# A change to a kernel

A Trainium2 kernel in raw Bass. Each change is traced through the code before it is run; then its result is given, and at the end why.

## The inputs

From the reference program:

~~~python
kernel_name = 'mk_decoder_postln_d1_seqx_r8_e80d7c'
~~~

The reference program's inputs, by name, type and shape:

~~~text
x: float32 [8, 256, 128]
ctx_1024: float32 [8, 256, 128]
L0_attn_ln_scale: float32 [128]
L0_attn_ln_bias: float32 [128]
L0_attn_qkv_kernel: float32 [128, 3, 1024]
L0_attn_out_kernel: float32 [1024, 128]
L0_xattn_Wq: float32 [128, 128]
L0_xattn_Wk: float32 [128, 128]
L0_xattn_Wv: float32 [128, 128]
L0_xattn_gru_wih: float32 [384, 128]
L0_xattn_gru_whh: float32 [384, 128]
L0_xattn_gru_bih: float32 [384]
L0_xattn_gru_bhh: float32 [384]
L0_xattn_slot_norm_w: float32 [128]
L0_xattn_input_norm_w: float32 [128]
L0_ffn_w_g: float32 [128, 8]
L0_ffn_c_fc: float32 [8, 128, 512]
L0_ffn_c_proj: float32 [8, 512, 128]
~~~

## The kernel

This version passes the check below. Parts that the changes do not touch are left out, as marked.

~~~python
from contextlib import ExitStack
import concourse.bass as bass
from concourse import mybir
F32 = mybir.dt.float32
BF16 = mybir.dt.bfloat16
I32 = mybir.dt.int32
U32 = mybir.dt.uint32
ALU = mybir.AluOpType
ACT = mybir.ActivationFunctionType
AX = mybir.AxisListType
P = 128
B8 = 8
S, B, D = 8, 256, 128
N = S * B
T = N // P
H, DH = 16, 64
HP = H // 2
SG = 4
GL = T // SG
QB = 32
ITERS = 3
E, TOPK, F = 8, 2, 512
CAP = int(TOPK * 1.25 * N / E)
CAP += CAP % 2
CT = CAP // P
NT = E * CT
FC = F // P
NOWHERE = 1 << 20
OFF = -1.0e30
NEG_INF = -1.0e9
LN_EPS, RMS_EPS, SUM_EPS, OUT_EPS = 1e-6, 1e-6, 1e-6, 1e-5
def build(nc, x, ctx_in, ln_scale, ln_bias, qkv_w, out_w, Wq, Wk, Wv, wih, whh, bih, bhh,
          slot_w, input_w, w_g, c_fc, c_proj, out):
    with ExitStack() as ctx:
        def sb(name, shape, dt=F32):
            return ctx.enter_context(nc.sbuf_tensor(name, shape, dt))
        def sem(name):
            return ctx.enter_context(nc.semaphore(name))
        ps = ctx.enter_context(nc.psum_tensor("ps", [P, 8, 512], F32))
        xg = sb("xg", [P, T, D])
        ctx_t = sb("ctx_t", [P, T, D])
        wqkv = sb("wqkv", [P, 3 * H * DH])
        wo = sb("wo", [P, HP, D])
# ... lines 44 to 49 left out
        full_mask = sb("full_mask", [P, P])
        mask = sb("mask", [P, QB])
        ones_b = sb("ones_b", [P, P], BF16)
        before = sb("before", [P, P], BF16)
# ... lines 54 to 56 left out
        mv = sb("mv", [P, T, 2])
        var = sb("var", [P, T])
        rs = sb("rs", [P, T])
        rt = sb("rt", [P, T])
        xn = sb("xn", [P, GL, D])
        lnT = sb("lnT", [P, GL * P])
        pool_a = sb("pool_a", [P, HP * 512])
        pool_k = sb("pool_k", [P, HP * GL * 2 * P])
# ... lines 65 to 67 left out
        kz = pool_k[:, :].rearrange("p (h g z n) -> p h g z n", h=HP, g=GL, z=2)
# ... lines 69 to 75 left out
        ctxT = sb("ctxT", [P, HP, P])
# ... lines 77 to 97 left out
        def carve(pool, n):
            at[0] += n
            assert at[0] <= pool.shape[1], at[0]
            return pool[:, at[0] - n:at[0]]
# ... lines 102 to 157 left out
        slot_i = sb("slot_i", [P, TOPK * T], I32)
        x2_rows = nc.dram_tensor("x2_rows", [N, D], F32, kind="Internal").ap()
        results = nc.dram_tensor("results", [TOPK * N, D], F32, kind="Internal").ap()
        ld_x, ld_ctx, ld_w, ld_wo, ld_vec = (sem(n) for n in ("ld_x", "ld_ctx", "ld_w", "ld_wo", "ld_vec"))
        consts = sem("consts")
        zeroed = sem("zeroed")
        dve_link = sem("dve_link")
        xn_ready = sem("xn_ready")
        b0_full, b0_free = sem("b0_full"), sem("b0_free")
        b1_full, b1_free_dve, b1_free_act = sem("b1_full"), sem("b1_free_dve"), sem("b1_free_act")
        s_full0, s_full1, s_free0, s_free1 = sem("s_full0"), sem("s_full1"), sem("s_free0"), sem("s_free1")
        shifted, exped, probs, spread = sem("shifted"), sem("exped"), sem("probs"), sem("spread")
        pv0, pv1, ctx0, ctx1 = sem("pv0"), sem("pv1"), sem("ctx0"), sem("ctx1")
        ld_small, ld_bias, ld_in = sem("ld_small"), sem("ld_bias"), sem("ld_in")
# ... lines 172 to 193 left out
        stored = sem("stored")
        block = ctx.enter_context(nc.Block())
        B0_ITEMS = 1 + HP + GL
        B1_ITEMS = HP + GL + GL
        def b0_item(sg, k):
            return B0_ITEMS * sg + k
        def b1_item(sg, first, k):
            if first:
                return k if k <= HP else k - 2
            return B1_ITEMS * sg - 2 + k
        def wait(eng, s, value):
            if not (isinstance(value, int) and value <= 0):
                eng.wait_ge(s, value)
        BLOCKS = ITERS * B8
        @block.sync
        def _(sp):
            for s in range(S):
                sp.dma_start(xg[s:s + 8 * 15 + 1:8, :, :], x[s].rearrange("(g l) c -> l g c", l=16)).then_inc(ld_x, 16)
            sp.dma_start(wqkv[:, :], qkv_w.rearrange("c t k -> c (t k)")).then_inc(ld_w, 16)
            sp.dma_start(wo[:, :, :], out_w.rearrange("(h k) c -> k h c", k=P)).then_inc(ld_wo, 16)
            sp.dma_start(ctx_t[:, :, :], ctx_in.rearrange("s (t p) c -> p (s t) c", p=P)).then_inc(ld_ctx, 16)
            sp.wait_ge(zeroed, 3)
            for a in range(TOPK * N // (P * 8)):
                sp.dma_start(results[a * P * 8:(a + 1) * P * 8, :].rearrange("(p j) c -> p j c", j=8),
                             zeros[:, :].rearrange("p (j c) -> p j c", j=8)).then_inc(r_zeroed, 16)
            def load_weights(e, r, reuse):
                if reuse:
                    sp.wait_ge(pr_full, e - 1)
                sp.dma_start(cfc[:, r, :], c_fc[e]).then_inc(ld_we[r], 16)
                sp.dma_start(cpr[:, r, :, :], c_proj[e].rearrange("(f p) d -> p f d", p=P)).then_inc(ld_we[r], 16)
            load_weights(0, 0, False)
            load_weights(1, 1, False)
            for half in range(2):
                sp.wait_ge(x2_ready, 2 * half + 2)
                sp.dma_start(x2_rows[half * N // 2:(half + 1) * N // 2, :].rearrange("(t p) c -> p t c", p=P),
                             x2[:, half * T // 2:(half + 1) * T // 2, :]).then_inc(x2_stored, 16)
            for e in range(2, E):
                load_weights(e, e % 2, True)
            for r in range(2):
                sp.wait_ge(returned[r], 16 * NT // 2)
            for q in range(4):
                for k in range(TOPK):
                    sp.dma_start(part[k][:, 4 * q:4 * q + 4, :],
                                 results[k * N + q * 512:k * N + (q + 1) * 512, :].rearrange("(t p) c -> p t c", p=P)
                                 ).then_inc(ld_part[q], 16)
            out_t = out.rearrange("s (t p) c -> p (s t) c", p=P)
            for q in range(4):
                sp.wait_ge(y_ready, q + 1)
                sp.dma_start(out_t[:, 4 * q:4 * q + 4, :], h[:, 4 * q:4 * q + 4, :]).then_inc(stored, 16)
            sp.wait_ge(stored, 64)
        @block.gpsimd
        def _(pool):
            pool.memset(ident[:, :], 0.0).then_inc(consts, 1)
            pool.memset(full_mask[:, :], 0.0).then_inc(consts, 1)
            pool.wait_ge(consts, 2)
            pool.affine_select(out=ident[:, :], in_=ident[:, :], compare_op=ALU.not_equal, fill=1.0,
# ... lines 250 to 253 left out
            cols = full_mask[:, :].rearrange("p (a s) -> p a s", s=S)
            pool.affine_select(out=cols, in_=cols, compare_op=ALU.is_ge, fill=OFF,
                               base=S - 1, pattern=[[S, P // S], [0, S]], channel_multiplier=-1).then_inc(consts, 1)
            pool.memset(pool_k[:, :], 0.0).then_inc(zeroed, 1)
            pool.memset(pool_p[:, :], 0.0).then_inc(zeroed, 1)
            pool.memset(zeros[:, :], 0.0).then_inc(zeroed, 1)
            pool.memset(ones_b[:, :], 1.0).then_inc(consts, 1)
            pool.memset(before[:, :], 1.0).then_inc(consts, 1)
# ... lines 262 to 290 left out
            def send_back(e, r):
                pool.wait_ge(eo_ready, e + 1)
                for j in range(CT):
                    c = e * CT + j
                    pool.indirect_dma_start(results[:, :], bass.IndirectOffsetOnAxis(t_dst[:, c:c + 1], 0),
                                            eo[:, r, j, :], None, bounds_check=TOPK * N - 1, oob_is_err=False
                                            ).then_inc(returned[r], 16)
# ... lines 298 to 306 left out
                send_back(e, e % 2)
        @block.tensor
        def _(pe):
            def free_b0(item):
                if not (isinstance(item, int) and item == 0):
                    pe.wait_ge(b0_free, item)
            def free_b1(sg, first, k):
                item = b1_item(sg, first, k)
                if not (isinstance(item, int) and item == 0):
                    pe.wait_ge(b1_free_dve, item)
                if k <= HP and not (isinstance(sg, int) and sg == SG):
                    keys = HP * sg + k
                    if not (isinstance(keys, int) and keys == 0):
                        pe.wait_ge(b1_free_act, keys)
            def project(sg, first):
                pe.wait_ge(xn_ready, sg + 1)
                free_b0(b0_item(sg, 0))
                for g in range(GL):
                    last = pe.transpose(ps[:, 0, g * P:(g + 1) * P], xn[:, g, :], ident[:, :])
                last.then_inc(b0_full, 1)
                pe.wait_ge(b0_free, b0_item(sg, 1))
                for hp in range(HP):
                    free_b0(b0_item(sg, 1 + hp))
                    pe.matmul(ps[:, 0, :], wqkv[:, hp * P:(hp + 1) * P], lnT[:, :], start=True, stop=True
                              ).then_inc(b0_full, 1)
                    free_b1(sg, first, hp)
                    pe.matmul(ps[:, 1, :], wqkv[:, (HP + hp) * P:(HP + hp + 1) * P], lnT[:, :],
                              start=True, stop=True).then_inc(b1_full, 1)
            def values(sg, first):
                for g in range(GL):
                    for half in range(2):
                        if half == 0:
                            free_b0(b0_item(sg, 1 + HP + g))
                        else:
                            free_b1(sg, first, HP + 2 + g)
                        pe.matmul(ps[:, half, :], lnT[:, g * P:(g + 1) * P],
                                  wqkv[:, 2 * H * DH + half * 512:2 * H * DH + (half + 1) * 512],
                                  start=True, stop=True).then_inc(b1_full if half else b0_full, 1)
            def scores(sg, first, g):
                n = GL * sg + g
                if g == 0:
                    pe.wait_ge(b0_free, b0_item(sg, 1 + HP))
                    pe.wait_ge(b1_free_dve, b1_item(sg, first, HP))
                    pe.wait_ge(b1_free_act, HP * sg + HP)
                for half in range(2):
                    if not (first and g == 0):
                        pe.wait_ge(s_free1 if half else s_free0, n)
                    for k in range(4):
                        hp = 4 * half + k
                        last = pe.matmul(ps[:, 2 + 2 * half + k // 2, (k % 2) * 256:(k % 2) * 256 + 256],
                                         qT[:, hp, g * P:(g + 1) * P],
                                         kz[:, hp, g, :, :].rearrange("p z n -> p (z n)"), start=True, stop=True)
                    last.then_inc(s_full1 if half else s_full0, 1)
            def weigh(sg, g, first):
                n = GL * sg + g
                pe.wait_ge(spread, n + 1)
                pe.wait_ge(b0_free, b0_item(sg, 2 + HP + g))
                pe.wait_ge(b1_free_dve, b1_item(sg, first, HP + 3 + g))
                for half in range(2):
                    if not (first and g == 0):
                        pe.wait_ge(ctx1 if half else ctx0, n)
                    for hd in range(8 * half, 8 * half + 8):
                        lo = (hd % 2) * DH
                        last = pe.matmul(ps[lo:lo + DH, 6 + half, (hd // 2 % 4) * P:(hd // 2 % 4 + 1) * P],
                                         v[:, g, hd * DH:(hd + 1) * DH], pbd[:, g % 2, hd, :],
                                         start=True, stop=True)
                    last.then_inc(pv1 if half else pv0, 1)
            def output(body_sg, first, k, n):
                pe.wait_ge(ctx0, n + 1)
                pe.wait_ge(ctx1, n + 1)
                free_b1(body_sg, first, k)
                for hp in range(HP):
                    last = pe.matmul(ps[:, 1, 0:P], ctxT[:, hp, :], wo[:, hp, :], start=(hp == 0), stop=(hp == HP - 1))
                last.then_inc(b1_full, 1)
            def supergroup(sg, first):
                project(sg, first)
                if not first:
                    weigh(sg - 1, 2, False)
                scores(sg, first, 0)
                if not first:
                    output(sg, first, HP, GL * sg - 2)
                    weigh(sg - 1, 3, False)
                scores(sg, first, 1)
                if not first:
                    output(sg, first, HP + 1, GL * sg - 1)
                values(sg, first)
                weigh(sg, 0, first)
                scores(sg, first, 2)
                output(sg, first, HP + 2 + GL, GL * sg)
                weigh(sg, 1, first)
                scores(sg, first, 3)
                output(sg, first, HP + 3 + GL, GL * sg + 1)
            pe.wait_ge(consts, 5)
            pe.wait_ge(ld_small, 16 * 5)
            pe.matmul(ps[:, 2, 0:P], w_nat[:, 1, :], w_nat[:, 0, :], start=True, stop=True)
            for k in range(2, 5):
                pe.transpose(ps[:, 2, (k - 1) * P:k * P], w_nat[:, k, :], ident[:, :])
            for k in range(5, 9):
                last = pe.transpose(ps[:, 3, (k - 5) * P:(k - 4) * P], w_nat[:, k, :], ident[:, :])
            last.then_inc(turned_w, 1)
            pe.wait_ge(w_done_dve, 4)
            pe.wait_ge(ld_w, 16)
            pe.wait_ge(zeroed, 3)
            pe.wait_ge(ld_wo, 16)
            supergroup(0, True)
            with pe.Fori(1, SG) as sg:
                supergroup(sg, False)
            weigh(SG - 1, 2, False)
            output(SG, False, 0, GL * SG - 2)
            weigh(SG - 1, 3, False)
            output(SG, False, 1, GL * SG - 1)
            for q in range(4):
                pe.wait_ge(c_scaled, q + 1)
                for k in range(4):
# ... lines 421 to 432 left out
            for q in range(4):
                pe.wait_ge(x1_ready, q + 1)
                if q > 1:
                    pe.wait_ge(v_free, q - 1)
                if q == 1:
                    pe.wait_ge(b1_free_dve, b1_item(SG, False, 2))
                bank = (0, 1, 2, 3)[q]
                for k in range(4):
                    last = pe.transpose(ps[:, bank, k * P:(k + 1) * P], xg[:, 4 * q + k, :], ident[:, :])
# ... lines 442 to 575 left out
        def _(dve):
            links = [0]
            def link(ins, base=None):
                links[0] += 1
                ins.then_inc(dve_link, 1)
                dve.wait_ge(dve_link, links[0] if base is None else base + links[0])
            def rsqrt(base, a, y, t):
                link(dve.tensor_scalar(t.bitcast(I32), a.bitcast(I32), 1, None, ALU.logical_shift_right), base)
                link(dve.tensor_scalar(y.bitcast(I32), t.bitcast(I32), -1.0, float(0x5F3759DF), ALU.mult, ALU.add), base)
                for _ in range(3):
                    link(dve.tensor_tensor(t, y, y, ALU.mult), base)
                    link(dve.scalar_tensor_tensor(t, t, -0.5, a, ALU.mult, ALU.mult), base)
                    link(dve.scalar_tensor_tensor(y, t, 1.5, y, ALU.add, ALU.mult), base)
            def stats(g0, g1, src, eps):
                for g in range(g0, g1):
                    last = dve.bn_stats(st[:, g, :], src[:, g, :])
                link(last)
                for g in range(g0, g1):
                    last = dve.bn_aggr(mv[:, g, :], st[:, g, :])
                link(last)
                link(dve.tensor_scalar(var[:, g0:g1], mv[:, g0:g1, 1], eps, None, ALU.add))
                rsqrt(None, var[:, g0:g1], rs[:, g0:g1], rt[:, g0:g1])
            def normalise_in(sg, first):
                if not first:
                    dve.wait_ge(b0_full, b0_item(sg, 0) - B0_ITEMS + 1)
                for g in range(GL):
                    last = dve.tensor_scalar(xn[:, g, :], xg[:, GL * sg + g, :], mv[:, GL * sg + g, 0:1],
                                             rs[:, bass.ds(GL * sg + g, 1)] if not isinstance(sg, int) else rs[:, GL * sg + g:GL * sg + g + 1],
                                             ALU.subtract, ALU.mult)
                last.then_inc(xn_ready, 1)
            def key_low(sg, first, hp):
                dve.wait_ge(b1_full, b1_item(sg, first, hp) + 1)
                dve.tensor_copy(kz[0:DH, hp, :, 0, :], ps[0:DH, 1, :].rearrange("p (g n) -> p g n", g=GL)
                                ).then_inc(b1_free_dve, 1)
            def value_high(sg, first, g):
                dve.wait_ge(b1_full, b1_item(sg, first, HP + 2 + g) + 1)
                dve.tensor_copy(v[:, g, 512:1024], ps[:, 1, :]).then_inc(b1_free_dve, 1)
            def diagonal(n, g, base):
                dve.wait_ge(s_full0, n + 1)
                src = ps[:, 2:4, :].rearrange("p b (h k) -> p (b h) k", h=4)
                for q in range(4):
                    r = slice(QB * q, QB * q + QB)
                    last = dve.tensor_tensor(sc[r, g % 2, 0:8, :], src[r, :, QB * q:QB * q + QB],
                                             mask[r, :].unsqueeze(1).to_broadcast([QB, 8, QB]), ALU.add)
                last.then_inc(s_free0, 1)
            def shift(n, g, base):
                dve.wait_ge(s_free1, n + 1)
                hi = sc[:, g % 2, 8:16, :]
                link(dve.tensor_tensor(hi, hi, mask[:, :].unsqueeze(1).to_broadcast([P, 8, QB]), ALU.add), base)
                link(dve.tensor_reduce(mx[:, :], sc[:, g % 2, :, :], AX.X, ALU.max), base)
                dve.tensor_tensor(sc[:, g % 2, :, :], sc[:, g % 2, :, :],
                                  mx[:, :].unsqueeze(2).to_broadcast([P, H, QB]), ALU.subtract).then_inc(shifted, 1)
            def divide(n, g, base, reuse):
                dve.wait_ge(exped, n + 1)
                link(dve.tensor_reduce(sm[:, :], pc[:, g % 2, :, :], AX.X, ALU.add), base)
                link(dve.reciprocal(sm[:, :], sm[:, :]), base)
                link(dve.tensor_tensor(pc[:, g % 2, :, :], pc[:, g % 2, :, :],
                                       sm[:, :].unsqueeze(2).to_broadcast([P, H, QB]), ALU.mult), base)
                if reuse:
                    dve.wait_ge(spread, n - 1)
                dve.transpose(pt[:, g % 2, :, :].rearrange("p h k -> p (h k)"),
                              pc[:, g % 2, :, :].rearrange("p h k -> p (h k)")).then_inc(probs, 1)
            def context_high(n):
                dve.wait_ge(pv1, n + 1)
                dve.tensor_copy(ctxT[:, 4:8, :], ps[:, 7, :].rearrange("p (h n) -> p h n", h=4)).then_inc(ctx1, 1)
            def residual(body_sg, first, k, n):
                dve.wait_ge(b1_full, b1_item(body_sg, first, k) + 1)
                row = xg[:, n, :]
                dve.tensor_tensor(row, row, ps[:, 1, 0:P], ALU.add).then_inc(b1_free_dve, 1)
                dve.wait_ge(b1_free_dve, b1_item(body_sg, first, k) + 1)
                dve.bn_stats(st[:, n, :], row)
            def supergroup(sg, first, base):
                normalise_in(sg, first)
                if not first:
                    divide(GL * sg - 1, 3, base, True)
                for hp in range(HP):
                    key_low(sg, first, hp)
                if not first:
                    context_high(GL * sg - 2)
                diagonal(GL * sg, 0, base)
                shift(GL * sg, 0, base)
                if not first:
                    residual(sg, first, HP, GL * sg - 2)
                    context_high(GL * sg - 1)
                divide(GL * sg, 0, base, not first)
                diagonal(GL * sg + 1, 1, base)
                shift(GL * sg + 1, 1, base)
                if not first:
                    residual(sg, first, HP + 1, GL * sg - 1)
                for g in range(GL):
                    value_high(sg, first, g)
                    if g == 1:
                        divide(GL * sg + 1, 1, base, not first)
                if first:
                    stats(GL, T, xg, LN_EPS)
                    dve.wait_ge(ld_ctx, 16)
                for g in range(GL):
                    dve.bn_stats(c_st[:, GL * sg + g, :], ctx_t[:, GL * sg + g, :])
                context_high(GL * sg)
                diagonal(GL * sg + 2, 2, base)
                shift(GL * sg + 2, 2, base)
                residual(sg, first, HP + 2 + GL, GL * sg)
                divide(GL * sg + 2, 2, base, True)
                context_high(GL * sg + 1)
                diagonal(GL * sg + 3, 3, base)
                shift(GL * sg + 3, 3, base)
                residual(sg, first, HP + 3 + GL, GL * sg + 1)
            dve.wait_ge(consts, 5)
            dve.wait_ge(ld_small, 16 * 5)
            dve.wait_ge(ld_in, 32)
            dve.wait_ge(turned_w, 1)
            for dst, src, sc1 in ((w_kq[:, :], ps[:, 2, 0:P], lnv[:, 3:4]), (w_v[:, :], ps[:, 2, P:2 * P], lnv[:, 3:4])):
                dve.tensor_scalar(dst, src, sc1, None, ALU.mult).then_inc(w_done_dve, 1)
            dve.tensor_copy(w_ih[:, D:3 * D], ps[:, 2, 2 * P:4 * P])
            dve.tensor_copy(w_ih[:, 0:D], ps[:, 3, 0:P]).then_inc(w_done_dve, 1)
            dve.tensor_copy(w_hh[:, :], ps[:, 3, P:4 * P]).then_inc(w_done_dve, 1)
            for q in range(4):
                last = dve.tensor_copy(mask[QB * q:QB * q + QB, :], full_mask[QB * q:QB * q + QB, QB * q:QB * q + QB])
            link(last)
            dve.wait_ge(ld_x, 16 * S)
            dve.wait_ge(zeroed, 3)
            stats(0, GL, xg, LN_EPS)
            supergroup(0, True, None)
            done = links[0]
            PER = 5 * GL
            with dve.Fori(1, SG) as sg:
                supergroup(sg, False, sg * PER - PER)
                assert links[0] - done == PER, links[0] - done
            links[0] = done + PER * (SG - 1)
            divide(T - 1, 3, None, True)
            context_high(T - 2)
            residual(SG, False, 0, T - 2)
            context_high(T - 1)
            residual(SG, False, 1, T - 1)
            for g in range(T):
                last = dve.bn_aggr(c_mv[:, g, :], c_st[:, g, :])
            link(last)
# ... lines 713 to 742 left out
            def squares(b):
                for t in (2 * b, 2 * b + 1):
                    last = dve.tensor_tensor_reduce(sq_out[:, t % 2 * D:t % 2 * D + D], h[:, t, :], h[:, t, :], 1.0, 0.0, ALU.mult, ALU.add,
                                                    sq[:, t:t + 1])
                return last
            def slot_scale(t0, t1, base):
                link(dve.tensor_scalar(var[:, t0:t1], sq[:, t0:t1], 1.0 / D, RMS_EPS, ALU.mult, ALU.add), base)
                rsqrt(base, var[:, t0:t1], r_h[:, t0:t1], rt[:, t0:t1])
# ... lines 751 to 813 left out
            PER_IT = 8 * (2 + 2 + 1 + 1 + 1) + 2 * 12
# ... lines 815 to 845 left out
            QN = TOPK * T
# ... lines 847 to 895 left out
            def take_batch(e, r):
                dve.wait_ge(xeT_full, e + 1)
                src = ps[:, 0:2, :].rearrange("p b n -> p (b n)")[:, 0:CAP]
                dve.tensor_copy(xeT[:, r, :], src).then_inc(xeT_free, 1)
# ... lines 900 to 930 left out
        def _(act):
            def turned(sg):
                act.wait_ge(b0_full, b0_item(sg, 0) + 1)
                act.activation(lnT[:, :], ps[:, 0, :], ACT.Identity, bias=lnv[:, 1:2], scale=lnv[:, 0:1]
                               ).then_inc(b0_free, 1)
            def query(sg, hp):
                act.wait_ge(b0_full, b0_item(sg, 1 + hp) + 1)
                act.activation(qT[:, hp, :], ps[:, 0, :], ACT.Copy).then_inc(b0_free, 1)
            def key_high(sg, first, hp):
                act.wait_ge(b1_full, b1_item(sg, first, hp) + 1)
                act.activation(kz[DH:P, hp, :, 1, :], ps[DH:P, 1, :].rearrange("p (g n) -> p g n", g=GL), ACT.Copy
                               ).then_inc(b1_free_act, 1)
            def value_low(sg, g):
                act.wait_ge(b0_full, b0_item(sg, 1 + HP + g) + 1)
                act.activation(v[:, g, 0:512], ps[:, 0, :], ACT.Copy).then_inc(b0_free, 1)
            def diagonal(n, g, reuse):
                act.wait_ge(s_full1, n + 1)
                if reuse:
                    act.wait_ge(shifted, n - 1)
                src = ps[:, 4:6, :].rearrange("p b (h k) -> p (b h) k", h=4)
                for q in range(4):
                    r = slice(QB * q, QB * q + QB)
                    last = act.activation(sc[r, g % 2, 8:16, :], src[r, :, QB * q:QB * q + QB], ACT.Copy)
                last.then_inc(s_free1, 1)
            def exponent(n, g, reuse):
                act.wait_ge(shifted, n + 1)
                if reuse:
                    act.wait_ge(probs, n - 1)
                act.activation(pc[:, g % 2, :, :], sc[:, g % 2, :, :], ACT.Exp, scale=float(DH) ** -0.5
                               ).then_inc(exped, 1)
            def expand(n, g, reuse):
                act.wait_ge(probs, n + 1)
                if reuse:
                    act.wait_ge(pv1, n - 1)
                for q in range(4):
                    r = slice(QB * q, QB * q + QB)
                    last = act.activation(pbd[r, g % 2, :, QB * q:QB * q + QB], pt[r, g % 2, :, :], ACT.Copy)
                last.then_inc(spread, 1)
            def context_low(n):
                act.wait_ge(pv0, n + 1)
                act.activation(ctxT[:, 0:4, :], ps[:, 6, :].rearrange("p (h n) -> p h n", h=4), ACT.Copy
                               ).then_inc(ctx0, 1)
            def supergroup(sg, first):
                turned(sg)
                for hp in range(HP):
                    query(sg, hp)
                    key_high(sg, first, hp)
                    if hp == 1 and not first:
                        expand(GL * sg - 1, 3, True)
                if not first:
                    context_low(GL * sg - 2)
                diagonal(GL * sg, 0, not first)
                exponent(GL * sg, 0, not first)
                if not first:
                    context_low(GL * sg - 1)
                expand(GL * sg, 0, not first)
                diagonal(GL * sg + 1, 1, not first)
                exponent(GL * sg + 1, 1, not first)
                for g in range(GL):
                    value_low(sg, g)
                    if g == 1:
                        expand(GL * sg + 1, 1, not first)
                context_low(GL * sg)
                diagonal(GL * sg + 2, 2, True)
                exponent(GL * sg + 2, 2, True)
                expand(GL * sg + 2, 2, True)
                context_low(GL * sg + 1)
                diagonal(GL * sg + 3, 3, True)
                exponent(GL * sg + 3, 3, True)
            act.dma_start(lnv[:, 0:1], ln_scale.rearrange("(p a) -> p a", a=1)).then_inc(ld_vec, 16)
            act.dma_start(lnv[:, 1:2], ln_bias.rearrange("(p a) -> p a", a=1)).then_inc(ld_vec, 16)
            act.dma_start(lnv[:, 2:3], slot_w.rearrange("(p a) -> p a", a=1)).then_inc(ld_in, 16)
            act.dma_start(lnv[:, 3:4], input_w.rearrange("(p a) -> p a", a=1)).then_inc(ld_in, 16)
            for k, w in enumerate((Wq, Wk, Wv)):
                act.dma_start(w_nat[:, k, :], w).then_inc(ld_small, 16)
            act.dma_start(w_nat[:, 3:6, :], wih.rearrange("(g p) c -> p g c", p=P)).then_inc(ld_small, 16)
            act.dma_start(w_nat[:, 6:9, :], whh.rearrange("(g p) c -> p g c", p=P)).then_inc(ld_small, 16)
            for k in range(3):
                act.dma_start(b_rows[k:k + 1, 0, :], bih.rearrange("(a n) -> a n", a=1)).then_inc(ld_bias, 16)
                act.dma_start(b_rows[k:k + 1, 1, :], bhh.rearrange("(a n) -> a n", a=1)).then_inc(ld_bias, 16)
            act.dma_start(wg[:, :], w_g).then_inc(ld_bias, 16)
            act.wait_ge(ld_vec, 32)
            act.wait_ge(zeroed, 3)
            supergroup(0, True)
            with act.Fori(1, SG) as sg:
                supergroup(sg, False)
            expand(T - 1, 3, True)
            context_low(T - 2)
            context_low(T - 1)
# ... lines 1020 to 1040 left out
            def keep_turned(n, b):
                act.wait_ge(t12_full, n + 1)
                act.activation(snh[:, b % 4, :], ps[:, 0, :], ACT.Copy).then_inc(snh_ready, 1)
# ... lines 1044 to 1051 left out
            def keep_updates(n, b):
                act.wait_ge(t3_full, n + 1)
                act.activation(updT[:, b % 2, :], ps[:, 3, 0:256], ACT.Copy).then_inc(updT_ready, 1)
# ... lines 1055 to 1059 left out
            def new_tanh(n, b):
                act.wait_ge(npre_ready, n + 1)
                act.activation(new[:, b % 2, :, :], new[:, b % 2, :, :], ACT.Tanh).then_inc(new_ready, 1)
# ... lines 1063 to 1092 left out
            def experts(pair):
                for r in range(2):
                    gelu(pair, r, 2 * pair + r)
# ... lines 1096 to 1098 left out
_INS = ['x', 'ctx_1024', 'L0_attn_ln_scale', 'L0_attn_ln_bias', 'L0_attn_qkv_kernel', 'L0_attn_out_kernel',
# ... lines 1100 to 1102 left out
def kernel(**inputs):
# ... lines 1104 to 1108 left out
    for name in _INS:
        a = np.ascontiguousarray(inputs[name])
        arrays[f"in_{name}"] = a
        args.append(nc.dram_tensor(f"in_{name}", a.shape, mybir.dt.from_np(a.dtype), kind="ExternalInput").ap())
    args.append(nc.dram_tensor("out", (S, B, D), F32, kind="ExternalOutput").ap())
# ... lines 1114 to 1117 left out
~~~

## The check

Each version is built for the chip and then run in the instruction-level simulator with its race detector on. The run must end, and the outputs must be finite and agree with the reference within bounds. A version can fail by a data race, a semaphore race, a deadlock, NaN or inf, wrong values, a read of memory that it has not written, or a refusal by the build. The simulator fills memory that was never written with NaN and refuses most reads of bytes that still belong to an earlier tile.

## Change 1, to the kernel above

~~~diff
--- before.py
+++ after.py
@@ -158,13 +158,14 @@
         slot_i = sb("slot_i", [P, TOPK * T], I32)
         x2_rows = nc.dram_tensor("x2_rows", [N, D], F32, kind="Internal").ap()
         results = nc.dram_tensor("results", [TOPK * N, D], F32, kind="Internal").ap()
-        ld_x, ld_ctx, ld_w, ld_wo, ld_vec = (sem(n) for n in ("ld_x", "ld_ctx", "ld_w", "ld_wo", "ld_vec"))
+        ld_x, ld_x_rest, ld_ctx, ld_w, ld_wo, ld_vec = (sem(n) for n in ("ld_x", "ld_x_rest", "ld_ctx", "ld_w", "ld_wo", "ld_vec"))
         consts = sem("consts")
         zeroed = sem("zeroed")
         dve_link = sem("dve_link")
         xn_ready = sem("xn_ready")
         b0_full, b0_free = sem("b0_full"), sem("b0_free")
         b1_full, b1_free_dve, b1_free_act = sem("b1_full"), sem("b1_free_dve"), sem("b1_free_act")
+        o_full, o_free = sem("o_full"), sem("o_free")
         s_full0, s_full1, s_free0, s_free1 = sem("s_full0"), sem("s_full1"), sem("s_free0"), sem("s_free1")
         shifted, exped, probs, spread = sem("shifted"), sem("exped"), sem("probs"), sem("spread")
         pv0, pv1, ctx0, ctx1 = sem("pv0"), sem("pv1"), sem("ctx0"), sem("ctx1")
@@ -194,25 +195,27 @@
         stored = sem("stored")
         block = ctx.enter_context(nc.Block())
         B0_ITEMS = 1 + HP + GL
-        B1_ITEMS = HP + GL + GL
+        B1_ITEMS = HP + GL
         def b0_item(sg, k):
             return B0_ITEMS * sg + k
-        def b1_item(sg, first, k):
-            if first:
-                return k if k <= HP else k - 2
-            return B1_ITEMS * sg - 2 + k
+        def b1_item(sg, k):
+            return B1_ITEMS * sg + k
         def wait(eng, s, value):
             if not (isinstance(value, int) and value <= 0):
                 eng.wait_ge(s, value)
         BLOCKS = ITERS * B8
         @block.sync
         def _(sp):
-            for s in range(S):
-                sp.dma_start(xg[s:s + 8 * 15 + 1:8, :, :], x[s].rearrange("(g l) c -> l g c", l=16)).then_inc(ld_x, 16)
+            def load_tokens(g0, g1, loaded):
+                for g in range(g0, g1):
+                    sp.dma_start(xg[:, g, :], x[:, g * 16:(g + 1) * 16, :].rearrange("s l c -> l s c")
+                                 ).then_inc(loaded, 16)
+            load_tokens(0, GL, ld_x)
             sp.dma_start(wqkv[:, :], qkv_w.rearrange("c t k -> c (t k)")).then_inc(ld_w, 16)
+            load_tokens(GL, T, ld_x_rest)
             sp.dma_start(wo[:, :, :], out_w.rearrange("(h k) c -> k h c", k=P)).then_inc(ld_wo, 16)
             sp.dma_start(ctx_t[:, :, :], ctx_in.rearrange("s (t p) c -> p (s t) c", p=P)).then_inc(ld_ctx, 16)
-            sp.wait_ge(zeroed, 3)
+            sp.wait_ge(zeroed, 4)
             for a in range(TOPK * N // (P * 8)):
                 sp.dma_start(results[a * P * 8:(a + 1) * P * 8, :].rearrange("(p j) c -> p j c", j=8),
                              zeros[:, :].rearrange("p (j c) -> p j c", j=8)).then_inc(r_zeroed, 16)
@@ -254,7 +257,7 @@
             cols = full_mask[:, :].rearrange("p (a s) -> p a s", s=S)
             pool.affine_select(out=cols, in_=cols, compare_op=ALU.is_ge, fill=OFF,
                                base=S - 1, pattern=[[S, P // S], [0, S]], channel_multiplier=-1).then_inc(consts, 1)
-            pool.memset(pool_k[:, :], 0.0).then_inc(zeroed, 1)
+            pool.memset(kz[0:DH, :, :, 1, :], 0.0).then_inc(zeroed, 1)
             pool.memset(pool_p[:, :], 0.0).then_inc(zeroed, 1)
             pool.memset(zeros[:, :], 0.0).then_inc(zeroed, 1)
             pool.memset(ones_b[:, :], 1.0).then_inc(consts, 1)
@@ -307,46 +310,36 @@
                 send_back(e, e % 2)
         @block.tensor
         def _(pe):
-            def free_b0(item):
-                if not (isinstance(item, int) and item == 0):
-                    pe.wait_ge(b0_free, item)
-            def free_b1(sg, first, k):
-                item = b1_item(sg, first, k)
-                if not (isinstance(item, int) and item == 0):
-                    pe.wait_ge(b1_free_dve, item)
-                if k <= HP and not (isinstance(sg, int) and sg == SG):
-                    keys = HP * sg + k
-                    if not (isinstance(keys, int) and keys == 0):
-                        pe.wait_ge(b1_free_act, keys)
-            def project(sg, first):
+            def turn_tokens(sg):
                 pe.wait_ge(xn_ready, sg + 1)
-                free_b0(b0_item(sg, 0))
+                wait(pe, b0_free, b0_item(sg, 0))
                 for g in range(GL):
                     last = pe.transpose(ps[:, 0, g * P:(g + 1) * P], xn[:, g, :], ident[:, :])
                 last.then_inc(b0_full, 1)
-                pe.wait_ge(b0_free, b0_item(sg, 1))
+            def project(sg):
                 for hp in range(HP):
-                    free_b0(b0_item(sg, 1 + hp))
+                    pe.wait_ge(b0_free, b0_item(sg, 1 + hp))
                     pe.matmul(ps[:, 0, :], wqkv[:, hp * P:(hp + 1) * P], lnT[:, :], start=True, stop=True
                               ).then_inc(b0_full, 1)
-                    free_b1(sg, first, hp)
+                    wait(pe, b1_free_dve, b1_item(sg, hp))
+                    wait(pe, b1_free_act, HP * sg + hp)
                     pe.matmul(ps[:, 1, :], wqkv[:, (HP + hp) * P:(HP + hp + 1) * P], lnT[:, :],
                               start=True, stop=True).then_inc(b1_full, 1)
-            def values(sg, first):
+            def values(sg):
                 for g in range(GL):
-                    for half in range(2):
-                        if half == 0:
-                            free_b0(b0_item(sg, 1 + HP + g))
-                        else:
-                            free_b1(sg, first, HP + 2 + g)
-                        pe.matmul(ps[:, half, :], lnT[:, g * P:(g + 1) * P],
-                                  wqkv[:, 2 * H * DH + half * 512:2 * H * DH + (half + 1) * 512],
-                                  start=True, stop=True).then_inc(b1_full if half else b0_full, 1)
+                    pe.wait_ge(b0_free, b0_item(sg, 1 + HP + g))
+                    pe.matmul(ps[:, 0, :], lnT[:, g * P:(g + 1) * P], wqkv[:, 2 * H * DH:2 * H * DH + 512],
+                              start=True, stop=True).then_inc(b0_full, 1)
+                    pe.wait_ge(b1_free_dve, b1_item(sg, HP + g))
+                    if g == 0:
+                        pe.wait_ge(b1_free_act, HP * sg + HP)
+                    pe.matmul(ps[:, 1, :], lnT[:, g * P:(g + 1) * P], wqkv[:, 2 * H * DH + 512:3 * H * DH],
+                              start=True, stop=True).then_inc(b1_full, 1)
             def scores(sg, first, g):
                 n = GL * sg + g
                 if g == 0:
                     pe.wait_ge(b0_free, b0_item(sg, 1 + HP))
-                    pe.wait_ge(b1_free_dve, b1_item(sg, first, HP))
+                    pe.wait_ge(b1_free_dve, b1_item(sg, HP))
                     pe.wait_ge(b1_free_act, HP * sg + HP)
                 for half in range(2):
                     if not (first and g == 0):
@@ -361,43 +354,60 @@
                 n = GL * sg + g
                 pe.wait_ge(spread, n + 1)
                 pe.wait_ge(b0_free, b0_item(sg, 2 + HP + g))
-                pe.wait_ge(b1_free_dve, b1_item(sg, first, HP + 3 + g))
+                pe.wait_ge(b1_free_dve, b1_item(sg, HP + 1 + g))
                 for half in range(2):
                     if not (first and g == 0):
                         pe.wait_ge(ctx1 if half else ctx0, n)
+                        if half == 1:
+                            pe.wait_ge(o_free, n)
                     for hd in range(8 * half, 8 * half + 8):
                         lo = (hd % 2) * DH
                         last = pe.matmul(ps[lo:lo + DH, 6 + half, (hd // 2 % 4) * P:(hd // 2 % 4 + 1) * P],
                                          v[:, g, hd * DH:(hd + 1) * DH], pbd[:, g % 2, hd, :],
                                          start=True, stop=True)
                     last.then_inc(pv1 if half else pv0, 1)
-            def output(body_sg, first, k, n):
+            def output(n):
                 pe.wait_ge(ctx0, n + 1)
                 pe.wait_ge(ctx1, n + 1)
-                free_b1(body_sg, first, k)
                 for hp in range(HP):
-                    last = pe.matmul(ps[:, 1, 0:P], ctxT[:, hp, :], wo[:, hp, :], start=(hp == 0), stop=(hp == HP - 1))
-                last.then_inc(b1_full, 1)
-            def supergroup(sg, first):
-                project(sg, first)
+                    last = pe.matmul(ps[:, 7, 0:P], ctxT[:, hp, :], wo[:, hp, :], start=(hp == 0), stop=(hp == HP - 1))
+                last.then_inc(o_full, 1)
+            def supergroup(sg, first, final):
+                project(sg)
                 if not first:
                     weigh(sg - 1, 2, False)
                 scores(sg, first, 0)
                 if not first:
-                    output(sg, first, HP, GL * sg - 2)
+                    output(GL * sg - 2)
                     weigh(sg - 1, 3, False)
                 scores(sg, first, 1)
                 if not first:
-                    output(sg, first, HP + 1, GL * sg - 1)
-                values(sg, first)
+                    output(GL * sg - 1)
+                values(sg)
                 weigh(sg, 0, first)
                 scores(sg, first, 2)
-                output(sg, first, HP + 2 + GL, GL * sg)
+                if not final:
+                    turn_tokens(sg + 1)
+                output(GL * sg)
                 weigh(sg, 1, first)
                 scores(sg, first, 3)
-                output(sg, first, HP + 3 + GL, GL * sg + 1)
+                output(GL * sg + 1)
             pe.wait_ge(consts, 5)
+            turn_tokens(0)
+            pe.wait_ge(ld_w, 16)
+            pe.wait_ge(zeroed, 4)
+            pe.wait_ge(ld_wo, 16)
+            supergroup(0, True, False)
+            with pe.Fori(1, SG - 1) as sg:
+                supergroup(sg, False, False)
+            supergroup(SG - 1, False, True)
+            weigh(SG - 1, 2, False)
+            output(T - 2)
+            weigh(SG - 1, 3, False)
+            output(T - 1)
             pe.wait_ge(ld_small, 16 * 5)
+            pe.wait_ge(s_free0, T)
+            pe.wait_ge(s_free1, T)
             pe.matmul(ps[:, 2, 0:P], w_nat[:, 1, :], w_nat[:, 0, :], start=True, stop=True)
             for k in range(2, 5):
                 pe.transpose(ps[:, 2, (k - 1) * P:k * P], w_nat[:, k, :], ident[:, :])
@@ -405,16 +415,6 @@
                 last = pe.transpose(ps[:, 3, (k - 5) * P:(k - 4) * P], w_nat[:, k, :], ident[:, :])
             last.then_inc(turned_w, 1)
             pe.wait_ge(w_done_dve, 4)
-            pe.wait_ge(ld_w, 16)
-            pe.wait_ge(zeroed, 3)
-            pe.wait_ge(ld_wo, 16)
-            supergroup(0, True)
-            with pe.Fori(1, SG) as sg:
-                supergroup(sg, False)
-            weigh(SG - 1, 2, False)
-            output(SG, False, 0, GL * SG - 2)
-            weigh(SG - 1, 3, False)
-            output(SG, False, 1, GL * SG - 1)
             for q in range(4):
                 pe.wait_ge(c_scaled, q + 1)
                 for k in range(4):
@@ -434,8 +434,6 @@
                 pe.wait_ge(x1_ready, q + 1)
                 if q > 1:
                     pe.wait_ge(v_free, q - 1)
-                if q == 1:
-                    pe.wait_ge(b1_free_dve, b1_item(SG, False, 2))
                 bank = (0, 1, 2, 3)[q]
                 for k in range(4):
                     last = pe.transpose(ps[:, bank, k * P:(k + 1) * P], xg[:, 4 * q + k, :], ident[:, :])
@@ -595,20 +593,20 @@
                 link(last)
                 link(dve.tensor_scalar(var[:, g0:g1], mv[:, g0:g1, 1], eps, None, ALU.add))
                 rsqrt(None, var[:, g0:g1], rs[:, g0:g1], rt[:, g0:g1])
-            def normalise_in(sg, first):
-                if not first:
-                    dve.wait_ge(b0_full, b0_item(sg, 0) - B0_ITEMS + 1)
+            def normalise_in(sg):
+                wait(dve, b0_full, b0_item(sg - 1, 1))
                 for g in range(GL):
-                    last = dve.tensor_scalar(xn[:, g, :], xg[:, GL * sg + g, :], mv[:, GL * sg + g, 0:1],
-                                             rs[:, bass.ds(GL * sg + g, 1)] if not isinstance(sg, int) else rs[:, GL * sg + g:GL * sg + g + 1],
+                    n = GL * sg + g
+                    last = dve.tensor_scalar(xn[:, g, :], xg[:, n, :], mv[:, n, 0:1],
+                                             rs[:, n:n + 1] if isinstance(n, int) else rs[:, bass.ds(n, 1)],
                                              ALU.subtract, ALU.mult)
                 last.then_inc(xn_ready, 1)
-            def key_low(sg, first, hp):
-                dve.wait_ge(b1_full, b1_item(sg, first, hp) + 1)
+            def key_low(sg, hp):
+                dve.wait_ge(b1_full, b1_item(sg, hp) + 1)
                 dve.tensor_copy(kz[0:DH, hp, :, 0, :], ps[0:DH, 1, :].rearrange("p (g n) -> p g n", g=GL)
                                 ).then_inc(b1_free_dve, 1)
-            def value_high(sg, first, g):
-                dve.wait_ge(b1_full, b1_item(sg, first, HP + 2 + g) + 1)
+            def value_high(sg, g):
+                dve.wait_ge(b1_full, b1_item(sg, HP + g) + 1)
                 dve.tensor_copy(v[:, g, 512:1024], ps[:, 1, :]).then_inc(b1_free_dve, 1)
             def diagonal(n, g, base):
                 dve.wait_ge(s_full0, n + 1)
@@ -638,50 +636,75 @@
             def context_high(n):
                 dve.wait_ge(pv1, n + 1)
                 dve.tensor_copy(ctxT[:, 4:8, :], ps[:, 7, :].rearrange("p (h n) -> p h n", h=4)).then_inc(ctx1, 1)
-            def residual(body_sg, first, k, n):
-                dve.wait_ge(b1_full, b1_item(body_sg, first, k) + 1)
+            def residual(n):
+                dve.wait_ge(o_full, n + 1)
                 row = xg[:, n, :]
-                dve.tensor_tensor(row, row, ps[:, 1, 0:P], ALU.add).then_inc(b1_free_dve, 1)
-                dve.wait_ge(b1_free_dve, b1_item(body_sg, first, k) + 1)
+                dve.tensor_tensor(row, row, ps[:, 7, 0:P], ALU.add).then_inc(o_free, 1)
+                dve.wait_ge(o_free, n + 1)
                 dve.bn_stats(st[:, n, :], row)
-            def supergroup(sg, first, base):
-                normalise_in(sg, first)
-                if not first:
-                    divide(GL * sg - 1, 3, base, True)
+            def supergroup(sg, first, final, base):
                 for hp in range(HP):
-                    key_low(sg, first, hp)
+                    key_low(sg, hp)
+                    if hp == 0 and not first:
+                        residual(GL * sg - 3)
+                    if hp == 2 and not first:
+                        divide(GL * sg - 1, 3, base, True)
                 if not first:
                     context_high(GL * sg - 2)
                 diagonal(GL * sg, 0, base)
                 shift(GL * sg, 0, base)
                 if not first:
-                    residual(sg, first, HP, GL * sg - 2)
+                    residual(GL * sg - 2)
+                divide(GL * sg, 0, base, not first)
+                if not first:
                     context_high(GL * sg - 1)
-                divide(GL * sg, 0, base, not first)
                 diagonal(GL * sg + 1, 1, base)
                 shift(GL * sg + 1, 1, base)
                 if not first:
-                    residual(sg, first, HP + 1, GL * sg - 1)
+                    residual(GL * sg - 1)
                 for g in range(GL):
-                    value_high(sg, first, g)
+                    value_high(sg, g)
                     if g == 1:
-                        divide(GL * sg + 1, 1, base, not first)
-                if first:
-                    stats(GL, T, xg, LN_EPS)
-                    dve.wait_ge(ld_ctx, 16)
+                        if first:
+                            dve.wait_ge(ld_x_rest, 16 * (T - GL))
+                            stats(GL, T, xg, LN_EPS)
+                            dve.wait_ge(ld_ctx, 16)
+                divide(GL * sg + 1, 1, base, not first)
+                if not final:
+                    normalise_in(sg + 1)
+                context_high(GL * sg)
                 for g in range(GL):
                     dve.bn_stats(c_st[:, GL * sg + g, :], ctx_t[:, GL * sg + g, :])
-                context_high(GL * sg)
                 diagonal(GL * sg + 2, 2, base)
                 shift(GL * sg + 2, 2, base)
-                residual(sg, first, HP + 2 + GL, GL * sg)
+                residual(GL * sg)
                 divide(GL * sg + 2, 2, base, True)
                 context_high(GL * sg + 1)
                 diagonal(GL * sg + 3, 3, base)
                 shift(GL * sg + 3, 3, base)
-                residual(sg, first, HP + 3 + GL, GL * sg + 1)
+            dve.memset(kz[DH:P, :, :, 0, :], 0.0).then_inc(zeroed, 1)
+            dve.wait_ge(ld_x, 16 * GL)
+            stats(0, GL, xg, LN_EPS)
+            normalise_in(0)
             dve.wait_ge(consts, 5)
-            dve.wait_ge(ld_small, 16 * 5)
+            for q in range(4):
+                last = dve.tensor_copy(mask[QB * q:QB * q + QB, :], full_mask[QB * q:QB * q + QB, QB * q:QB * q + QB])
+            link(last)
+            dve.wait_ge(zeroed, 4)
+            supergroup(0, True, False, None)
+            done = links[0]
+            PER = 5 * GL
+            with dve.Fori(1, SG - 1) as sg:
+                supergroup(sg, False, False, sg * PER - PER)
+                assert links[0] - done == PER, links[0] - done
+            links[0] = done + PER * (SG - 2)
+            supergroup(SG - 1, False, True, None)
+            residual(T - 3)
+            divide(T - 1, 3, None, True)
+            context_high(T - 2)
+            residual(T - 2)
+            context_high(T - 1)
+            residual(T - 1)
             dve.wait_ge(ld_in, 32)
             dve.wait_ge(turned_w, 1)
             for dst, src, sc1 in ((w_kq[:, :], ps[:, 2, 0:P], lnv[:, 3:4]), (w_v[:, :], ps[:, 2, P:2 * P], lnv[:, 3:4])):
@@ -689,24 +712,6 @@
             dve.tensor_copy(w_ih[:, D:3 * D], ps[:, 2, 2 * P:4 * P])
             dve.tensor_copy(w_ih[:, 0:D], ps[:, 3, 0:P]).then_inc(w_done_dve, 1)
             dve.tensor_copy(w_hh[:, :], ps[:, 3, P:4 * P]).then_inc(w_done_dve, 1)
-            for q in range(4):
-                last = dve.tensor_copy(mask[QB * q:QB * q + QB, :], full_mask[QB * q:QB * q + QB, QB * q:QB * q + QB])
-            link(last)
-            dve.wait_ge(ld_x, 16 * S)
-            dve.wait_ge(zeroed, 3)
-            stats(0, GL, xg, LN_EPS)
-            supergroup(0, True, None)
-            done = links[0]
-            PER = 5 * GL
-            with dve.Fori(1, SG) as sg:
-                supergroup(sg, False, sg * PER - PER)
-                assert links[0] - done == PER, links[0] - done
-            links[0] = done + PER * (SG - 1)
-            divide(T - 1, 3, None, True)
-            context_high(T - 2)
-            residual(SG, False, 0, T - 2)
-            context_high(T - 1)
-            residual(SG, False, 1, T - 1)
             for g in range(T):
                 last = dve.bn_aggr(c_mv[:, g, :], c_st[:, g, :])
             link(last)
@@ -936,8 +941,8 @@
             def query(sg, hp):
                 act.wait_ge(b0_full, b0_item(sg, 1 + hp) + 1)
                 act.activation(qT[:, hp, :], ps[:, 0, :], ACT.Copy).then_inc(b0_free, 1)
-            def key_high(sg, first, hp):
-                act.wait_ge(b1_full, b1_item(sg, first, hp) + 1)
+            def key_high(sg, hp):
+                act.wait_ge(b1_full, b1_item(sg, hp) + 1)
                 act.activation(kz[DH:P, hp, :, 1, :], ps[DH:P, 1, :].rearrange("p (g n) -> p g n", g=GL), ACT.Copy
                                ).then_inc(b1_free_act, 1)
             def value_low(sg, g):
@@ -970,13 +975,15 @@
                 act.wait_ge(pv0, n + 1)
                 act.activation(ctxT[:, 0:4, :], ps[:, 6, :].rearrange("p (h n) -> p h n", h=4), ACT.Copy
                                ).then_inc(ctx0, 1)
-            def supergroup(sg, first):
-                turned(sg)
+            def supergroup(sg, first, final):
                 for hp in range(HP):
                     query(sg, hp)
-                    key_high(sg, first, hp)
-                    if hp == 1 and not first:
-                        expand(GL * sg - 1, 3, True)
+                    key_high(sg, hp)
+                    if not first:
+                        if hp == 1:
+                            exponent(GL * sg - 1, 3, True)
+                        if hp == 5:
+                            expand(GL * sg - 1, 3, True)
                 if not first:
                     context_low(GL * sg - 2)
                 diagonal(GL * sg, 0, not first)
@@ -985,18 +992,20 @@
                     context_low(GL * sg - 1)
                 expand(GL * sg, 0, not first)
                 diagonal(GL * sg + 1, 1, not first)
+                value_low(sg, 0)
+                value_low(sg, 1)
                 exponent(GL * sg + 1, 1, not first)
-                for g in range(GL):
-                    value_low(sg, g)
-                    if g == 1:
-                        expand(GL * sg + 1, 1, not first)
+                value_low(sg, 2)
+                value_low(sg, 3)
                 context_low(GL * sg)
+                expand(GL * sg + 1, 1, not first)
                 diagonal(GL * sg + 2, 2, True)
+                if not final:
+                    turned(sg + 1)
                 exponent(GL * sg + 2, 2, True)
+                context_low(GL * sg + 1)
                 expand(GL * sg + 2, 2, True)
-                context_low(GL * sg + 1)
                 diagonal(GL * sg + 3, 3, True)
-                exponent(GL * sg + 3, 3, True)
             act.dma_start(lnv[:, 0:1], ln_scale.rearrange("(p a) -> p a", a=1)).then_inc(ld_vec, 16)
             act.dma_start(lnv[:, 1:2], ln_bias.rearrange("(p a) -> p a", a=1)).then_inc(ld_vec, 16)
             act.dma_start(lnv[:, 2:3], slot_w.rearrange("(p a) -> p a", a=1)).then_inc(ld_in, 16)
@@ -1010,10 +1019,13 @@
                 act.dma_start(b_rows[k:k + 1, 1, :], bhh.rearrange("(a n) -> a n", a=1)).then_inc(ld_bias, 16)
             act.dma_start(wg[:, :], w_g).then_inc(ld_bias, 16)
             act.wait_ge(ld_vec, 32)
-            act.wait_ge(zeroed, 3)
-            supergroup(0, True)
-            with act.Fori(1, SG) as sg:
-                supergroup(sg, False)
+            turned(0)
+            act.wait_ge(zeroed, 4)
+            supergroup(0, True, False)
+            with act.Fori(1, SG - 1) as sg:
+                supergroup(sg, False, False)
+            supergroup(SG - 1, False, True)
+            exponent(T - 1, 3, True)
             expand(T - 1, 3, True)
             context_low(T - 2)
             context_low(T - 1)
~~~

### Trace

1. The hunks in order.
 - Semaphores: `ld_x_rest`, `o_full`, `o_free` are new. `B1_ITEMS` goes from 16 to 12 and `b1_item` loses `first`.
 - SP: `xg` is loaded per token tile g, 4 DMAs on `ld_x` and 12 on `ld_x_rest`. The `zeroed` wait becomes 4.
 - Pool: the memset covers only `kz[0:DH, :, :, 1, :]`.
 - PE: `turn_tokens` leaves `project` and runs a supergroup ahead. `output` moves from bank 1 to bank 7. The `w_nat` setup moves after attention. The bank 1 wait at q == 1 goes.
 - DVE: it memsets `kz[DH:P, :, :, 0, :]`. `normalise_in`, `residual`, `divide` and the weight copies move, and the Fori runs 1..SG-1.
 - ACT: `turned`, `exponent`, `expand`, `value_low` and `context_low` are reordered.

2. Token load. Old: `xg[s:s + 8 * 15 + 1:8, :, :]` puts x[s, 16g+l] on partition 8l+s. New: the source order is l (16), s (8), c (128) into `xg[:, g, :]`, 128 x 128. Flat row 8l+s is the same partition, and both sides hold 16384 elements. The source is 3-D and the destination 2-D; nothing printed or in the Trainium skill says a DMA needs equal ranks. The destination steps partitions only in dim 0. The slowest dims 128 and 16 are both divisible by 16. This remains a builder question, not a seen fault.

3. Load counts. `ld_x` ends at 64 and DVE waits `16 * GL` = 64. `ld_x_rest` ends at 192 and the wait is 16*12 = 192, before `stats(GL, T, ...)`. Both waits ask for the full total, so no partial mix of DMAs can meet them. Rows 4..15 are first touched after that wait.

4. Zeroing. Does any part of `kz` reach the scores unwritten? Rows 0:64 z=1 come from Pool, rows 64:128 z=0 from DVE, rows 0:64 z=0 from `key_low`, rows 64:128 z=1 from `key_high`. These four are the whole tensor. `zeroed` is 3 from Pool plus 1 from DVE, and PE, ACT, DVE and SP wait for 4, which only all four meet. DVE's memset is its first instruction, so SP's longer wait cannot hang on it. Later carves of `pool_k` already found key data there, not only zeros.

5. Bank 0 ledger: 13 items per supergroup. `turn_tokens(1)` in body 0 waits `b0_free` 13, reached by `value_low(0, 3)`; it raises `b0_full` to 14, which `turned(1)` awaits. `project(1)` waits 14. Can `turned(sg+1)` overwrite `lnT` while `values(sg)` still reads it? The transpose follows those matmuls on PE, and the TensorE page of the Trainium skill has matmuls completing in program order, so `b0_full` 14 covers them. `xn`: `normalise_in(sg+1)` waits `b0_full >= 13*sg+1`, the end of `turn_tokens(sg)`. For sg = 0 the first call gives -12 and `wait` skips it.

6. Bank 1 ledger: 8 keys plus 4 high values give 12 `b1_full` and 12 `b1_free_dve`; ACT frees 8. Key hp of sg 2 waits 24+hp and 16+hp. Value 0 waits 12sg+8 from DVE and 8sg+8 from ACT. `weigh(3, 3)` waits b1_item(3, 12) = 48, the last free, which stands in for the removed q == 1 wait.

7. Bank 7. `weigh(n)` half 1 waits `ctx1 >= n` and `o_free >= n`: `context_high(n-1)` and `residual(n-1)` have read. `output(n)` waits `ctx1 >= n+1` before overwriting columns 0:128. `residual(n)` waits `o_full >= n+1`. So each PE write follows the last DVE read and a PSUM collision is excluded. The group starts at hp == 0 with no other matmul of that bank between, so accumulation is sound.

8. `ctxT` is single. `context_low(n+1)` needs `pv0` n+2, raised by a `weigh` placed after `output(n)` on PE: orders 2/output/3/output and 0/output/1/output hold. `kz` and `qT` are rewritten only after project(sg) products, which follow `scores(sg-1, 3)`. `v` is rewritten after `weigh(sg-1, 3)`.

9. `sc` reuse: could DVE's `diagonal(n)` overwrite `sc` before `exponent(n-2)` reads it, now that exponent 3 is deferred? `diagonal(4sg+1)` comes after `divide(4sg-1)`, run after key 2, which waits `exped`. `diagonal(4sg)` follows `divide(4sg-2)`; diagonals 2 and 3 follow divides 0 and 1 of the same body. On ACT, `exponent(4sg-1)` at hp 1 precedes `diagonal(4sg+1)`, and between them `expand(4sg-1)` at hp 5 waits `probs >= 4sg`, which `divide(4sg-1)` raises after its `exped` wait. `pc` waits `probs >= n-1`, `pt` waits `spread >= n-1`, `pbd` waits `pv1 >= n-1`.

10. Cycle hunt, body sg = 1. DVE after key 0 runs residual(1): needs `o_full` 2, from the last output of body 0, before `project(1)`. After key 2, divide(3) needs `exped` 4: ACT's exponent(3) at hp 1, with `shifted` 4 from body 0. expand(3) at hp 5 needs `probs` 4. PE weigh(2) needs `spread` 3 (body 0) and `o_free` 2. scores 0 and output(2) need ctx 3, placed right after the keys on ACT and DVE. weigh(3) needs `o_free` 3, residual(2) after shift(4), which needs only scores 0.
 divide(4) then context_high(3) need nothing later. output(3) needs ctx 4. value_high follows residual(3). exponent(5) needs shift(5), already ahead of residual(3). expand(5) needs divide(5), which needs that exponent. `turn_tokens(2)` needs `normalise_in(2)`, before context_high(4). residual(4) needs output(4), behind the turn. exponent(6) precedes context_low(5), so divide(6) proceeds and expand(6) follows. No cycle.

11. First and last trips. Body 0 skips the `not first` parts; scores 1 needs `s_free` 1. Fori covers 1 and 2, then body 3 is unrolled without a turn. Tail: ACT exponent(15), expand(15), context_low(14), (15). DVE residual(13), divide(15), context_high(14), residual(14), context_high(15), residual(15). PE weigh(14) needs `o_free` 14, given by residual(13). output(14) needs context_low(14), behind expand(15), which divide(15) serves. It ends.

12. Links: 4 shifts at 2 and 4 divides at 3 make 20 = PER. Base is 0 at sg 1 and 20 at sg 2. Then `done + PER * (SG - 2)` = done+40 serves body 3. `normalise_in` and `residual` add none. `residual` waits `o_free` n+1 before its bn_stats reads the row, so read-after-write is guarded as the Trainium skill's VectorE page demands.

13. Moved setup. PE waits `s_free0` and `s_free1` at 16 before writing banks 2 and 3; the last reads there are `diagonal(15)`. DVE reads them after `turned_w`. PE then waits `w_done_dve` 4, raised after residual(15), which also frees bank 7 for the later, partly omitted phases. The dropped DVE `ld_small` wait is implied by `turned_w`.

14. Stats. `stats(0, GL)` is linked before `normalise_in(0)`; `stats(GL, T)` is linked before `normalise_in(1)`. Residuals write `st` rows only after the aggregation used them. `mask` is linked before the first diagonal. `ident` is covered by `consts` 5, as the earlier transposes were.

15. Weighing: every ledger closes, no cycle appears and no access is unordered. The riskiest new access is output and residual sharing bank 7 with the weighted values, closed by `pe.wait_ge(o_free, n)`. The remaining doubt is the builder's view of the 3-D source against a 2-D destination. The forecast is a pass.

Verdict before the run: it passes the check (chance of passing: 82 in 100).

### Result

The version passed the check.

## Why change 1 passed

A near version failed with a semaphore race:

~~~text
SemaphoreRace: DVE (I-2213) waits for semaphore $100 ld_x >= 64, which can be met by SP (I-52) (incremented it to 16), SP (I-53) (incremented it to 32), SP (I-54) (incremented it to 48), SP (I-55) (incremented it to 64) and also by SP (I-54) (incremented it to 48), SP (I-55) (incremented it to 64), SP (I-57) (incremented it to 80), SP (I-58) (incremented it to 96): on hardware the wait may pass after either.
~~~

From that version to this one:

~~~diff
--- before.py
+++ after.py
@@ -159,5 +159,5 @@
         x2_rows = nc.dram_tensor("x2_rows", [N, D], F32, kind="Internal").ap()
         results = nc.dram_tensor("results", [TOPK * N, D], F32, kind="Internal").ap()
-        ld_x, ld_ctx, ld_w, ld_wo, ld_vec = (sem(n) for n in ("ld_x", "ld_ctx", "ld_w", "ld_wo", "ld_vec"))
+        ld_x, ld_x_rest, ld_ctx, ld_w, ld_wo, ld_vec = (sem(n) for n in ("ld_x", "ld_x_rest", "ld_ctx", "ld_w", "ld_wo", "ld_vec"))
         consts = sem("consts")
         zeroed = sem("zeroed")
@@ -207,11 +207,11 @@
         @block.sync
         def _(sp):
-            def load_tokens(g0, g1):
+            def load_tokens(g0, g1, loaded):
                 for g in range(g0, g1):
                     sp.dma_start(xg[:, g, :], x[:, g * 16:(g + 1) * 16, :].rearrange("s l c -> l s c")
-                                 ).then_inc(ld_x, 16)
-            load_tokens(0, GL)
+                                 ).then_inc(loaded, 16)
+            load_tokens(0, GL, ld_x)
             sp.dma_start(wqkv[:, :], qkv_w.rearrange("c t k -> c (t k)")).then_inc(ld_w, 16)
-            load_tokens(GL, T)
+            load_tokens(GL, T, ld_x_rest)
             sp.dma_start(wo[:, :, :], out_w.rearrange("(h k) c -> k h c", k=P)).then_inc(ld_wo, 16)
             sp.dma_start(ctx_t[:, :, :], ctx_in.rearrange("s (t p) c -> p (s t) c", p=P)).then_inc(ld_ctx, 16)
@@ -667,5 +667,5 @@
                     if g == 1:
                         if first:
-                            dve.wait_ge(ld_x, 16 * T)
+                            dve.wait_ge(ld_x_rest, 16 * (T - GL))
                             stats(GL, T, xg, LN_EPS)
                             dve.wait_ge(ld_ctx, 16)
~~~

The change could most easily have broken at its first token wait. DVE now starts `stats(0, GL, xg, LN_EPS)` after `dve.wait_ge(ld_x, 16 * GL)`, that is 64, while twelve more token loads may still be on the way.

The line that keeps this right is `load_tokens(GL, T, ld_x_rest)`. Only four DMAs increment `ld_x`, so 64 is its full total and no other set of increments can reach it. The second wait, `16 * (T - GL)` = 192, is likewise the full total of `ld_x_rest`.

The near version counted all sixteen loads on `ld_x`, through `.then_inc(ld_x, 16)` in both calls. Its message says `ld_x >= 64` can be met by I-52, I-53, I-54 and I-55, or also by I-54, I-55, I-57 and I-58. In the second case the first two loads need not have landed when `stats` reads `xg`.

The deciding rule is in the message. The DMA page of the Trainium skill agrees: a later DMA's early engine completions can fill the count of a shared semaphore, and transfers need not finish in issue order. Stale rows on a chip are possible for the near version; this was not run. The kernel before the change was protected by waiting for the whole total, `16 * S` = 128.

The trace in hindsight. Step 3 decided it: 64 and 192 are full totals, "so no partial mix of DMAs can meet them". The near version's message confirms that this was the risk.

Step 10 is false in "scores 0 and output(2) need ctx 3". Of the two, only `output(2)` waits for `ctx0` and `ctx1` at 3. `scores` waits for `b0_free` 22, `b1_free_dve` 20, `b1_free_act` 16 and `s_free0`, `s_free1` 4. Its "which needs only scores 0" is also short: `shift(4)` waits for `s_free1` 5, from ACT's `diagonal(4)`. No cycle follows from either.

Step 4's remark on later carves rested on left-out lines. The result settles step 2's doubt: the build accepts the 3-D source with the 2-D destination.

To carry over. When one bulk load is split so that a reader can start on its first part, check that each wait asks for the full total of its own semaphore, or that every increment it does not count is ordered after the wait or after the increments it counts; a partial count on a semaphore shared by DMAs in flight does not say which of them landed.
